# A change to a kernel

A Trainium2 kernel in raw Bass. Each change is traced through the code before it is run; then its result is given, and at the end why.

## The inputs

From the reference program:

~~~python
kernel_name = 'mk_adj_resnorm_d4_adj_128_c7d676'
~~~

The reference program's inputs, by name, type and shape:

~~~text
x: float32 [2708, 128]
adj: float32 [2708, 2708]
L0_gnn_W: float32 [128, 128]
L0_gnn_a: float32 [256, 1]
L1_gnn_W: float32 [128, 128]
L1_gnn_b: float32 [128]
L2_gnn_W: float32 [128, 128]
L2_gnn_a: float32 [64]
L3_gnn_msg_w: float32 [128, 256]
L3_gnn_msg_b: float32 [128]
L3_gnn_upd_w: float32 [128, 256]
L3_gnn_upd_b: float32 [128]
L3_gnn_ln_w: float32 [128]
L3_gnn_ln_b: float32 [128]
~~~

## The kernel

This version passes the check below. Parts that the changes do not touch are left out, as marked.

~~~python
from contextlib import ExitStack
import concourse.bass as bass
from concourse import mybir
F32 = mybir.dt.float32
BF16 = mybir.dt.bfloat16
I32 = mybir.dt.int32
U32 = mybir.dt.uint32
ALU = mybir.AluOpType
ACT = mybir.ActivationFunctionType
AX = mybir.AxisListType
P = 128
D = 128
HEADS, HD = 4, 32
SLOPE = 0.2
EPS = 1e-5
NEG_INF = 9.0e15
BANK = 512
NB = 22
# ... lines 19 to 32 stand in the diff
LISTED = EDGE + 128
EW = LISTED + 128
GROUPS2 = [(0, 4), (4, 4), (8, 4), (12, 4), (16, 3), (19, 2), (21, 1)]
QUEUE3 = 6
# ... lines 37 to 51 left out
class Steps:
    def __init__(self, eng, sem, per_call=0, always=None):
        self.eng, self.sem, self.per_call, self.always = eng, sem, per_call, always
        self.base, self.count = 0, 0
    def call(self, n):
        assert self.count in (0, self.per_call), self.count
        self.base, self.count = n * self.per_call, 0
    def done(self, instruction, apart=False):
        instruction.then_inc(self.sem, 1)
        self.count += 1
        if apart:
            wait_apart(self.eng, self.always, [(self.sem, self.base + self.count)])
        else:
            self.eng.wait_ge(self.sem, self.base + self.count)
def build(nc, x, xT, adj, adjT, w0, w0T, a0, w1T, b1, w2, w2T, a2, wsT, wdT, msg_b, u1T, u2T, upd_b, ln_w, ln_b, out):
    N = x.shape[0]
    LAST = N - P * (NB - 1)
# ... lines 69 to 80 left out
    with ctx:
        def sb(name, shape, dt=F32, life=ctx):
            return life.enter_context(nc.sbuf_tensor(name, shape, dt))
        def sem(name):
            return ctx.enter_context(nc.semaphore(name))
        def flat(buffer, at, n, w):
            return buffer[:, :, :].rearrange("p a b -> p (a b)")[:, at:at + n * w].rearrange("p (n w) -> p n w", w=w)
        def rn(n):
            return P if n < NB - 1 else LAST
        chunks = [(c, min(BANK, N - c)) for c in range(0, N, BANK)]
        CH = len(chunks)
        def blocks_of(c):
            return list(range(4 * c, min(4 * c + 4, NB)))
        def mm(pe, dst, lhsT, rhs, start, stop):
            return pe.matmul(dst, lhsT, rhs, start=start, stop=stop, skip_group_check=True)
        ident, ones = sb("ident", [P, P]), sb("ones", [P, P])
        others, before = sb("others", [P, P]), sb("before", [P, P])
        owned = sb("owned", [P, NB])
        iota = sb("iota", [P, CAP * P])
# ... lines 100 to 108 stand in the diff
        b1_b, b3_b = sb("b1_b", [P, D]), sb("b3_b", [P, 2 * D])
        lnw_b, lnb_b = sb("lnw_b", [P, D]), sb("lnb_b", [P, D])
        wa_sum, thr = sb("wa_sum", [P, 1]), sb("thr", [P, 1])
        flag = sb("flag", [P, 1], I32)
        X = sb("X", [P, NB, D])
        hwu = sb("hwu", [P, NB, W2])
        edges = sb("edges", [P, NB, 2 * SEGS * 8])
        lrow = sb("lrow", [P, NB])
# ... lines 117 to 125 stand in the diff
        gsum = sb("gsum", [P, 2])
        nmx0 = sb("nmx0", [P, 1])
        wts = sb("wts", [P, 3, NB])
        dinv = sb("dinv", [P, 2, NB])
        rz0 = sb("rz0", [P, 2, NB])
# ... lines 131 to 143 left out
        life = ExitStack()
        ring = sb("ring", [P, RING, N], life=life)
        binT = sb("binT", [P, 2, N], BF16, life=life)
        rows = sb("rows", [P, ROWS, N], life=life)
        xT_s = sb("xT_s", [P, NB * D], life=life)
        accT = sb("accT", [P, 2, BANK], life=life)
        tt = sb("tt", [P, 2, 4, D], life=life)
        xcT = sb("xcT", [P, 2, BANK], life=life)
        V64 = sb("V64", [P, 2, SEGS * 8], life=life)
        I64 = sb("I64", [P, 2, SEGS * 8], U32, life=life)
        pos8 = sb("pos8", [P, 2, 8], U32, life=life)
        j64 = sb("j64", [P, SEGS * 8], life=life)
        look = sb("look", [P, TOP, SEGS * 8], life=life)
        found = sb("found", [P, TOP], life=life)
# ... lines 158 to 164 stand in the diff
        layer2_life = ExitStack()
# ... lines 166 to 180 stand in the diff
        ownL = sb("ownL", [P, 2, CAP, D], life=life)
        entry, erow = sb("entry", [P, 11, CAP, 2], life=life), sb("erow", [P, 11, CAP], life=life)
        IO = sb("IO", [P, 11, CAP], I32, life=life)
        life.close()
        life = ExitStack()
# ... lines 186 to 209 left out
        GP = PAIRS
# ... lines 211 to 213 left out
        ps = ctx.enter_context(nc.psum_tensor("ps", [P, 8 * BANK], F32))
        def bank(b, at=0, width=BANK):
            return ps[:, b * BANK + at:b * BANK + at + width]
# ... lines 217 to 229 left out
        s_w, s_x, s_w2, s_diag, s_xl = sem("s_w"), sem("s_x"), sem("s_w2"), sem("s_diag"), sem("s_xl")
        s_ring = [sem(f"s_ring{b}") for b in range(RING)]
        s_rows = [sem(f"s_rows{b}") for b in range(ROWS)]
        s_later = [sem(f"s_later{b}") for b in range(ROWS)]
        s_n2, s_n3, s_out = sem("s_n2"), sem("s_n3"), [sem("s_out_a"), sem("s_out_b")]
# ... lines 235 to 253 stand in the diff
        o_look, o_ix, o_g = sem("o_look"), sem("o_ix"), sem("o_g")
        s_bad, s_flag = sem("s_bad"), sem("s_flag")
# ... lines 256 to 273 left out
        def layer1_io(sp, r):
            for h in range(2):
                sp.dma_start(own1_all[:, h::2, :],
                             bass.AP(own1.tensor, rows_of(0, h) * O1, [[O1, P], [PAIR * O1, PAIRS], [1, O1]])).then_inc(s_o1a, 16)
            for g in range(2):
                sp.wait_ge(s_p2c, 8 * r + 4 * g + 4)
                for t_, table, w, stored in ((n2t, near2, W2, s_st2), (o2t, own2, O2, s_st2o)):
                    for h in range(2):
                        n = g * GP + (g * GP + h) % 2
                        count = len(range(n, (g + 1) * GP, 2))
# ... lines 284 to 289 left out
        def layer1_act(act, r):
            for at, m in chunks:
                act.activation(g_xT[:, at:at + m], ps[:, at:at + m], ACT.Copy).then_inc(s_yc, 1)
            for g in range(2):
                act.wait_ge(s_mvg, 2 * r + g + 1)
                act.activation(stdg[:, g * GP:(g + 1) * GP], mvg[:, g * GP:(g + 1) * GP, 1], ACT.Sqrt,
                               bias=eps[:, 0:1]).then_inc(s_sg, 1)
# ... lines 297 to 299 left out
                act.activation(x2T[:, :, :], yps(g), ACT.Copy).then_inc(s_x2c, 1)
                for c, (q, m) in enumerate(threes):
# ... lines 302 to 305 left out
                    act.activation(o2t[:, n:n + m, D:O2], src[:, :, W2:W2 + HEADS], ACT.Copy).then_inc(s_p2c, 1)
        def layer1_pe(pe, r):
            pe.wait_ge(s_yc, len(chunks) * (r + 1))
# ... lines 309 to 376 left out
        def general_sp(sp):
# ... lines 378 to 384 left out
            def first(n, it, h):
                sp.dma_start(grows[:, 0, 0:N], adj[bass.ds(rows_of(it, h), P), :]).then_inc(g_in[1], 16)
# ... lines 387 to 396 left out
            def turns(n, l, table, w):
                def one(m, at, K):
                    sp.dma_start(G[:, 0:K, 0:w], table[bass.ds(at, K), :].partition_broadcast(P)).then_inc(g_rows[l], 16)
                    apart(sp, (g_prod[l], m + 1))
                every_turn(sp, n, one)
            def layer0(n, it, h):
                start = rows_of(it, h)
                sp.dma_start(grows[:, 0, 0:N], adj[bass.ds(start, P), :]).then_inc(g_in[0], 16)
# ... lines 405 to 448 left out
        def general_act(act):
# ... lines 450 to 464 left out
            def layer2(n, it, h):
                for c in range(HEADS):
                    act.wait_ge(g_dve[2], head_step(n, c, 3))
                    act.activation(grows[:, c, 0:N], grows[:, c, 0:N], ACT.Exp, bias=gnmx[:, c:c + 1],
                                   accum_out=Z[:, c:c + 1]).then_inc(g_act[2], 1)
# ... lines 470 to 487 left out
        def general_pe(pe):
# ... lines 489 to 508 left out
            def layer0(n, it, h):
# ... lines 510 to 514 left out
                mm(pe, prj[:, 0:D], xTb[:, :], w1T_s[:, :], True, True).then_inc(g_pe[0], 1)
# ... lines 516 to 521 left out
            def layer2(n, it, h):
                pe.wait_ge(g_dve[2], head_step(n, HEADS - 1, 3))
# ... lines 524 to 527 left out
                mm(pe, prj[:, 0:3 * D], xTb[:, :], w3c[:, :], True, True).then_inc(g_pe[2], 1)
            every_block(pe, layer2)
            def layer3(n, it, h):
# ... lines 531 to 533 left out
                mm(pe, prj[:, 0:D], xTb[:, :], u2T_s[:, :], True, True).then_inc(g_pe[3], 1)
            every_block(pe, layer3)
        def general_dve(dve):
            dve.wait_ge(g_wa, 1)
            dve.memset(zero[:, :], 0.0).then_inc(g_was, 1)
            dve.tensor_copy(wa1[:, :], ps[:, 0:2]).then_inc(g_was, 1)
            dve.wait_ge(g_was, 2)
            for half in range(2):
                dve.tensor_scalar(wag[:, half, :], ones[:, :], wa1[:, half:half + 1], None, ALU.mult).then_inc(g_wac, 1)
# ... lines 543 to 605 left out
            dve.wait_ge(g_st[2], 16 * 3 * HEADS)
            d2 = Steps(dve, g_dve[2], DVE2["table"], s_const)
            def layer2(n, it, h):
# ... lines 609 to 613 left out
                for c in range(HEADS):
                    dve.wait_ge(g_sj, n * (16 * HEADS) + 16 * (c + 1))
# ... lines 616 to 635 left out
                dve.wait_ge(g_st[2], n * 32 + (16 * 3 * HEADS + 32))
            every_block(dve, layer2)
            d3 = Steps(dve, g_dve[3], DVE3["out"], s_const)
            def layer3(n, it, h):
# ... lines 640 to 656 left out
                d3.done(dve.tensor_scalar(t[:, :], t[:, :], gmv[:, 0:1], grstd[:, 0:1], ALU.subtract, ALU.mult))
# ... lines 658 to 661 left out
                dve.wait_ge(g_act[3], step(n, ACT3, "std2"))
                d3.done(dve.reciprocal(grstd[:, :], gstd[:, 0:1]))
# ... lines 664 to 685 stand in the diff
        MAIN0 = NB - TAIL
        MAIN1 = NB - TAIL1
# ... lines 688 to 692 left out
        def turn3(n):
            return 2 * (n // 2) + pair3(n // 2).index(n)
        def first_slot(n):
            return 0 if n < NB - 1 else TOP
        past2 = [16 * count for first, count in GROUPS2] + [0]
        @block.sync
# ... lines 699 to 728 stand in the diff
                load_ring(j)
            for c in range(CH):
                blocks = blocks_of(c)
                sp.wait_ge(c_pr, c + 1)
                full = [n for n in blocks if n < NB - 1]
                sp.dma_start(bass.AP(near2f.tensor, blocks[0] * P * D, [[D, P], [P * D, len(full)], [1, D]]),
                             hwu[:, blocks[0]:blocks[0] + len(full), 0:D]).then_inc(s_n2, 16)
                if NB - 1 in blocks:
                    sp.dma_start(near2f[P * (NB - 1):N, :], hwu[0:LAST, NB - 1, 0:D]).then_inc(s_n2, 16)
            for g, (first, count) in enumerate(GROUPS2):
                sp.wait_ge(c_d, g + 1)
                if first < NB - 1:
                    sp.dma_start(bass.AP(near3.tensor, first * P * D, [[D, P], [P * D, count], [1, D]]),
                                 pd3[:, first:first + count, 0:D]).then_inc(s_n3, 16)
                else:
                    sp.dma_start(near3[P * (NB - 1):N, :], pd3[0:LAST, NB - 1, 0:D]).then_inc(s_n3, 16)
# ... lines 745 to 753 left out
        def _(pool):
# ... lines 755 to 768 left out
            pool.wait_ge(v_set, 1)
# ... lines 770 to 786 left out
            def gather(dst, table, index, signal):
                pool.indirect_dma_start(out=dst, out_offset=None, in_=table,
                                        in_offset=bass.IndirectOffsetOnAxis(ap=index, axis=0), engine_sem=o_g).then_inc(signal, 16)
            for dst, src in [(w2c[:, 0:D], w2), (w2T_s, w2T), (w1T_s[:, :], w1T), (w3c[:, 0:D], wdT),
# ... lines 791 to 794 left out
                pool.dma_start(dst, src).then_inc(s_w2, 16)
            for c in range(2):
                for g in range(HEADS):
                    pool.dma_start(a2_s[HD * g:HD * g + HD, HEADS * c + g:HEADS * c + g + 1],
                                   a2[HD * c:HD * c + HD].rearrange("(d a) -> d a", a=1)).then_inc(s_w2, 16)
# ... lines 800 to 814 stand in the diff
                                           posf[0:r, n, :].unsqueeze(2).broadcast_to([r, TOP, SEGS * 8]), ALU.subtract))
                lk.done(pool.tensor_scalar(look[0:r, :, :], look[0:r, :, :], 0.0, None, ALU.is_equal))
                lk.done(pool.tensor_tensor(look[0:r, :, :], look[0:r, :, :],
                                           edges[0:r, n, 0:SEGS * 8].unsqueeze(1).broadcast_to([r, TOP, SEGS * 8]), ALU.mult))
# ... lines 819 to 828 left out
            for g in range(NG3):
# ... lines 830 to 834 left out
                for n in range(2 * g, min(2 * g + 2, NB - 1)):
# ... lines 836 to 839 left out
                    for k in range(TOP):
                        gather(G3[0:rn(n), n % QUEUE3, k, :], near3[:, :], IX[0:rn(n), n, k:k + 1], s_g[n % QUEUE3])
        @block.scalar
        def _(act):
            act.wait_ge(v_set, 1)
            for g in range(8):
# ... lines 846 to 862 stand in the diff
            act.wait_ge(s_near, 32)
            def scale_hw(p):
                j = NB - 1 - p
                act.activation(hwu[0:rn(j), j, 0:D], hwu[0:rn(j), j, 0:D], ACT.Copy, scale=wts[0:rn(j), 0, j:j + 1]).then_inc(c_hws, 1)
            def sign0(p):
                j = NB - 1 - p
                act.wait_ge(s_ring[j % RING], in_layer0(j))
                if p >= 2:
                    act.wait_ge(p_z, p - 1)
                act.activation(binT[0:rn(j), p % 2, :], ring[0:rn(j), j % RING, :], ACT.Sign).then_inc(c_sg, 1)
# ... lines 873 to 878 left out
            def acc_copy(past, c, func):
# ... lines 880 to 883 left out
                act.activation(accT[:, c % 2, 0:m], ps[:, at:at + m], func).then_inc(c_acc, 1)
            def deviations(past, c):
                b = blocks_of(c)
                act.wait_ge(v_mv, past + c + 1)
                act.activation(std[:, b[0]:b[-1] + 1], mv[:, b[0]:b[-1] + 1, 1], ACT.Sqrt, bias=eps[:, 0:1]).then_inc(c_std, 1)
            def normal(past, c):
                act.wait_ge(v_nm, past + c + 1)
                for q, n in enumerate(blocks_of(c)):
                    last = act.activation(X[0:rn(n), n, :], tt[0:rn(n), c % 2, q, :], ACT.Identity, bias=nmr[0:rn(n), n:n + 1],
                                          scale=rstd[0:rn(n), n:n + 1])
                last.then_inc(c_x, 1)
            def transposed_copy(past, c, free, per_chunk):
                act.wait_ge(p_xT, past + c + 1)
                if c >= 2:
                    act.wait_ge(free, per_chunk * (c - 1))
                m = chunks[c][1]
# ... lines 900 to 926 stand in the diff
                    projected1(s - 4)
                if 0 <= s - 2 < CH:
                    deviations(0, s - 2)
                    normal(0, s - 2)
# ... lines 931 to 938 stand in the diff
                act.activation(binT[0:rn(j), j % 2, :], ring[0:rn(j), j % RING, :], ACT.Relu, scale=-1.0,
                               accum_out=negs[0:rn(j), j:j + 1]).then_inc(c_neg, 1)
# ... lines 941 to 959 left out
            def deviations2(g):
                first, count = GROUPS2[g]
                b = slice(first, first + count)
                act.wait_ge(v_mv, 2 * CH + g + 1)
                act.activation(std[:, b], mv[:, b, 1], ACT.Sqrt, bias=eps[:, 0:1]).then_inc(c_std, 1)
            deviations2(0)
            for g, (first, count) in enumerate(GROUPS2):
# ... lines 967 to 969 left out
                act.activation(x3T[:, :, :].rearrange("p n d -> p (n d)")[:, first * P:first * P + m], bank(2 + g % 2, 0, m),
                               ACT.Copy).then_inc(c_xT, 1)
# ... lines 972 to 974 left out
                act.activation(pd3[0:r, b, 0:D], bank(g % 2, 0, count * D)[0:r, :].rearrange("p (q w) -> p q w", w=D),
                               ACT.Copy).then_inc(c_d, 1)
            act.wait_ge(v_win, 1)
            act.activation(slot_weights, T8[:, :, :], ACT.Copy).then_inc(c_slots, 1)
# ... lines 979 to 985 left out
            def aggregated(g):
# ... lines 987 to 989 left out
                act.activation(aggS[:, g % 2, 0:P + rn(2 * g + 1)], bank(SUMS, 0, P + rn(2 * g + 1)), ACT.Copy).then_inc(c_aggS, 1)
# ... lines 991 to 995 left out
            def deviations3(g, first=0, last=2):
                for k in range(first, last):
                    act.wait_ge(v_mv, 2 * CH + len(GROUPS2) + 2 * g + k + 1)
                    act.activation(std[:, 2 * g:2 * g + 2], mv[:, 2 * g:2 * g + 2, 1], ACT.Sqrt, bias=eps[:, 0:1]).then_inc(c_std, 1)
# ... lines 1000 to 1013 left out
        def _(pe):
            pe.wait_ge(s_w, 16 * 3)
# ... lines 1016 to 1041 stand in the diff
            pe.wait_ge(v_e, 3)
            mm(pe, bank(7, P, 2), ones[0:2, :], gm[0:2, 0:2], True, True).then_inc(p_gm, 1)
            def share0(j, c):
                at, m = chunks[c]
# ... lines 1046 to 1055 stand in the diff
                j = NB - 1 - p
                pe.wait_ge(c_hws, p + 1)
                pe.wait_ge(s_ring[j % RING], in_layer0(j))
                for c in range(CH):
                    last = share0(j, c)
                last.then_inc(p_l0, 1)
                if p == 0:
                    pe.wait_ge(v_w3, 1)
# ... lines 1064 to 1066 left out
            def tail0(c):
                for j in range(TAIL - 1, -1, -1):
                    if c == 0:
                        pe.wait_ge(c_hws, NB - j)
                        pe.wait_ge(s_ring[j % RING], in_layer0(j))
# ... lines 1072 to 1083 left out
            def project1(c):
# ... lines 1085 to 1089 left out
                last.then_inc(p_hw1, 1)
# ... lines 1091 to 1097 left out
            def shares1_until(k):
                pe.wait_ge(c_hw1, k + 1)
                for j in range(min(4 * k + 4, RING - 1)):
# ... lines 1101 to 1104 left out
                    if k == CH - 1:
                        last.then_inc(p_l1, 1)
            for s in range(SLOTS):
                if s < CH:
# ... lines 1109 to 1122 stand in the diff
                    by_columns(0, s - 2)
                if 0 <= s - 3 < CH:
                    project1(s - 3)
                if 0 <= s - 4 < CH - 1:
                    shares1_until(s - 4)
# ... lines 1128 to 1135 stand in the diff
            def tail1(c):
                for j in range(MAIN1, NB):
                    if c == 0:
                        pe.wait_ge(s_ring[j % RING], in_layer1(j))
# ... lines 1140 to 1160 left out
            mm(pe, bank(7, NB, NB), ones[:, :], rank[:, 1, :], True, True).then_inc(p_rank, 1)
# ... lines 1162 to 1217 left out
            def aggregate(n):
                r = rn(n)
                pe.wait_ge(v_agg, turn3(n) + 1)
                mm(pe, bank(SUMS, n % 2 * P, r), agg[0:r, n % 2, :], ident[0:r, 0:r], False, turn3(n) % 2 == 1).then_inc(p_agg, 1)
# ... lines 1222 to 1244 left out
            mm(pe, prj[:, 0:1], ones[:, :], bads[:, :], True, True).then_inc(s_bad, 1)
# ... lines 1246 to 1249 left out
        def _(dve):
            few = Steps(dve, v_few)
            dve.memset(a2_s[:, :], 0.0)
            dve.memset(ones[:, :], 1.0)
            dve.memset(eps[:, :], EPS).then_inc(s_const, 1)
            dve.memset(edges[:, :, :], 0.0)
# ... lines 1256 to 1267 stand in the diff
            dve.memset(bad[:, :], 0.0)
# ... lines 1269 to 1287 stand in the diff
                dve.wait_ge(v_max, n * SEGS + s + 1)
# ... lines 1289 to 1298 stand in the diff
                if s:
                    places_of(n, s - 1)
            def extract_rest(n):
                r = rn(n)
                V, places8 = V64[0:r, n % 2, :], pos8[0:r, n % 2, :]
                places_of(n, SEGS - 1).then_inc(v_row, 1)
# ... lines 1305 to 1311 stand in the diff
                    dve.match_replace(edges[0:r, n, SEGS * 8:2 * SEGS * 8], T8[0:r, n, :], V, 0.0)
                else:
                    dve.tensor_copy(edges[0:r, n, SEGS * 8:2 * SEGS * 8], V)
                dve.tensor_tensor(edges[0:r, n, 0:SEGS * 8], I64[0:r, n % 2, :], offs[0:r, :], ALU.add)
                dve.tensor_copy(posf[0:r, n, :], places8[:, 0:TOP]).then_inc(v_pos, 1)
            def extract(first, last):
                for piece in range(first, last):
                    n, s = divmod(piece, SEGS + 1)
                    if s < SEGS:
                        extract_segment(n, s)
# ... lines 1322 to 1341 stand in the diff
            dve.wait_ge(p_gm, 1)
            dve.tensor_reduce(gm[0:2, 2:3], bank(7, 0, P)[0:2, :], AX.X, ALU.max).then_inc(v_e, 1)
            dve.wait_ge(v_e, 2)
            dve.tensor_scalar(gm[0:2, 0:2], ident[0:2, 0:2], gm[0:2, 2:3], None, ALU.mult).then_inc(v_e, 1)
            dve.wait_ge(p_gm, 2)
            dve.tensor_scalar(nmx0[:, :], bank(7, P, 1), -1.0, None, ALU.mult).then_inc(v_e, 1)
            dve.tensor_copy(gsum[:, :], bank(7, P, 2))
            dve.wait_ge(c_w, 1)
            few.done(dve.tensor_copy(w3[:, :, 0], wts[:, 0, :]))
            few.done(dve.tensor_tensor(wts[:, 1, :], wts[:, 0, :], w3[:, :, 0], ALU.subtract))
# ... lines 1352 to 1367 stand in the diff
                few.done(last)
                for q, n in enumerate(blocks_of(c)):
                    last = dve.bn_aggr(mv[0:rn(n), n, :], st6[0:rn(n), q, :])
                last.then_inc(v_mv, 1)
            def scales(past, c):
                b = slice(blocks_of(c)[0], blocks_of(c)[-1] + 1)
                dve.wait_ge(c_std, past + c + 1)
                few.done(dve.reciprocal(rstd[:, b], std[:, b]))
                dve.scalar_tensor_tensor(out=nmr[:, b], in0=mv[:, b, 0], scalar=-1.0, in1=rstd[:, b], op0=ALU.mult,
# ... lines 1377 to 1384 stand in the diff
                if c >= 2:
                    dve.wait_ge(c_x, c - 1)
                for q, n in enumerate(blocks_of(c)):
                    r = rn(n)
                    last = dve.scalar_tensor_tensor(out=tt[0:r, c % 2, q, :], in0=bank(c, q * D, D)[0:r, :], scalar=rz0[0:r, 1, n:n + 1],
                                                    in1=X[0:r, n, :], op0=ALU.mult, op1=ALU.add)
                few.done(last)
                stats(c)
                scales(0, c)
# ... lines 1394 to 1405 stand in the diff
                if c >= 2:
                    dve.wait_ge(c_x, CH + c - 1)
                for q, n in enumerate(blocks_of(c)):
                    r = rn(n)
                    last = dve.scalar_tensor_tensor(out=tt[0:r, c % 2, q, :], in0=bank(c, q * D, D)[0:r, :], scalar=dinv[0:r, 1, n:n + 1],
                                                    in1=X[0:r, n, :], op0=ALU.mult, op1=ALU.add)
# ... lines 1412 to 1414 left out
            dve.wait_ge(v_pos, NB)
# ... lines 1416 to 1422 left out
            dve.tensor_tensor(rank[:, 1, 1:NB], rank[:, 0, 1:NB], rank[:, 0, 0:NB - 1], ALU.subtract).then_inc(v_rank, 1)
            dve.wait_ge(s_diag, 32)
# ... lines 1425 to 1433 left out
            dve.wait_ge(p_l1, MAIN1)
# ... lines 1435 to 1446 left out
            def normal2(g, first, count):
                r, b = rn(first), slice(first, first + count)
                dve.wait_ge(s_g[g], 16 * count)
# ... lines 1450 to 1505 left out
            def update(g):
                b = slice(2 * g, 2 * g + 2)
                dve.wait_ge(c_h, g + 1)
                dve.tensor_tensor(t3[:, :, :], hh[:, :, :], X[:, b, :], ALU.add).then_inc(v_h, 1)
# ... lines 1510 to 1524 left out
            def checks():
# ... lines 1526 to 1542 left out
                dve.tensor_reduce(bads[:, :], bad[:, :], AX.X, ALU.add).then_inc(s_bad, 1)
            def own_parts(q):
# ... lines 1545 to 1547 left out
                for first, m, r in [(b[0], 4, P)] if q < CH - 1 else [(b[0], 1, P), (b[1], 1, LAST)]:
                    n, to = slice(first, first + m), at + (first - b[0]) * 2 * D
# ... lines 1550 to 1624 left out
    D = a["x"].shape[1]
# ... lines 1626 to 1644 left out
~~~

## The check

Each version is built for the chip and then run in the instruction-level simulator with its race detector on. The run must end, and the outputs must be finite and agree with the reference within bounds. A version can fail by a data race, a semaphore race, a deadlock, NaN or inf, wrong values, a read of memory that it has not written, or a refusal by the build. The simulator fills memory that was never written with NaN and refuses most reads of bytes that still belong to an earlier tile.

## Change 1, to the kernel above

~~~diff
--- before.py
+++ after.py
@@ -19,14 +19,11 @@
 SEGS = 8
 SEG = 340
 W2 = D + HEADS
-RING = 8
+RING = 9
 ROWS = 2
-EARLY = 4
-FIRST = 5
-AHEAD = 15
-LATE = 14
+AHEAD = 11
 TAIL = 7
-TAIL1 = 6
+TAIL1 = 5
 TOP = 7
 CAP = 4
 EDGE = 2 * 64 + 65
@@ -100,9 +97,10 @@
         places = sb("places", [P, SEGS * 8])
         offs = sb("offs", [P, SEGS * 8])
         ecol = sb("ecol", [P, CAP])
-        selz = sb("selz", [P, 4])
+        wa_s, wa_all = sb("wa_s", [P, 1]), sb("wa_all", [P, P])
+        blank = sb("blank", [P, P], BF16)
         eps = sb("eps", [P, 1])
-        w0T_s, w0a, w1T_s = sb("w0T_s", [P, D]), sb("w0a", [P, D + 1]), sb("w1T_s", [P, D])
+        w0T_s, w0_s, w1T_s = sb("w0T_s", [P, D]), sb("w0_s", [P, D]), sb("w1T_s", [P, D])
         w2c = sb("w2c", [P, D + 2 * HEADS])
         a0_s, a2_s = sb("a0_s", [P, 1]), sb("a2_s", [P, 2 * HEADS])
         w3c, u2T_s = sb("w3c", [P, 3 * D]), sb("u2T_s", [P, D])
@@ -117,9 +115,7 @@
         T8, diag = sb("T8", [P, NB, 8]), sb("diag", [P, NB])
         IX = sb("IX", [P, NB, TOP], I32)
         posf = sb("posf", [P, NB, TOP])
-        uf = sb("uf", [P, 2, NB])
-        u3 = sb("u3", [P, NB, 4], BF16)
-        w3 = sb("w3", [P, NB, 32], BF16)
+        w3 = sb("w3", [P, NB, 4], BF16)
         zd = sb("zd", [P, NB, 2])
         ee = sb("ee", [P, 2, NB])
         emx, gm = sb("emx", [P, 2]), sb("gm", [2, 3])
@@ -158,7 +154,6 @@
         life.close()
         hw1 = xT_s[:, :].rearrange("p (n d) -> p n d", d=D)
         w2T_s = accT[:, 0, 0:D]
-        zsb = xcT
         life = ExitStack()
         pd3 = sb("pd3", [P, NB, D], life=life)
         x3T = sb("x3T", [P, NB, P], life=life)
@@ -166,15 +161,19 @@
         G2 = sb("G2", [P, NB, D], life=layer2_life)
         sum2 = sb("sum2", [P, 2, 4, D], life=layer2_life)
         layer2_life.close()
-        G3 = sb("G3", [P, QUEUE3, TOP + 1, D], life=life)
         Go = sb("Go", [P, 2, CAP, D], life=life)
         agg = sb("agg", [P, 2, D], life=life)
         msgo, aggS = sb("msgo", [P, 2, CAP, D], life=life), sb("aggS", [P, 2, 2 * P], life=life)
         hh, xb = sb("hh", [P, 2, D], life=life), sb("xb", [P, 2, D], life=life)
         t3, yo = sb("t3", [P, 2, D], life=life), sb("yo", [P, 2, 2, D], life=life)
         A = sb("A", [P, CAP, 2 * P], life=life)
+        sb("to_ring_4", [P, 4 * N - 2 * NB * D - 40 * D], life=life)
         E2 = sb("E2", [P, NB, EW], life=life)
-        more = sb("more", [P, 2, NB, SEGS * 8], life=life)
+        G3 = sb("G3", [P, QUEUE3, TOP + 1, D], life=life)
+        sb("to_rows", [P, (RING + 1) * N - 4 * N - NB * EW - QUEUE3 * (TOP + 1) * D], life=life)
+        ranks_life = ExitStack()
+        more = sb("more", [P, 2, NB, SEGS * 8], life=ranks_life)
+        ranks_life.close()
         M = sb("M", [P, MSLOTS, CAP * P], life=life)
         Mh = sb("Mh", [P, 2, CAP * P], life=life)
         listed = sb("listed", [P, CAP, EDGE], life=life)
@@ -235,19 +234,19 @@
         s_g = [sem(f"s_g{b}") for b in range(8)]
         s_go = [sem("s_go_a"), sem("s_go_b")]
         k_set = sem("k_set")
-        (p_wa, p_hw, p_e, p_ecol, p_gm, p_w2a) = (sem("p_wa"), sem("p_hw"), sem("p_e"), sem("p_ecol"),
-                                                              sem("p_gm"), sem("p_w2a"))
-        p_l0, p_z, p_sum, p_hw1, p_l1 = sem("p_l0"), sem("p_z"), sem("p_sum"), sem("p_hw1"), sem("p_l1")
+        p_wa, p_hw, p_u, p_gm, p_w2a = sem("p_wa"), sem("p_hw"), sem("p_u"), sem("p_gm"), sem("p_w2a")
+        p_l0, p_z, p_hw1, p_l1 = sem("p_l0"), sem("p_z"), sem("p_hw1"), sem("p_l1")
         p_tail, p_t, p_xT, p_pr = sem("p_tail"), sem("p_t"), sem("p_xT"), sem("p_pr")
         p_rank, p_list, p_d = sem("p_rank"), sem("p_list"), sem("p_d")
         p_agg, p_opre, p_sums, p_nf = sem("p_agg"), sem("p_opre"), sem("p_sums"), sem("p_nf")
-        c_hw, c_sg, c_w, c_hws, c_zs = sem("c_hw"), sem("c_sg"), sem("c_w"), sem("c_hws"), sem("c_zs")
+        c_hw, c_rs, c_sg, c_w, c_hws = sem("c_hw"), sem("c_rs"), sem("c_sg"), sem("c_w"), sem("c_hws")
         c_acc, c_std, c_x, c_xT, c_hw1, c_pr = sem("c_acc"), sem("c_std"), sem("c_x"), sem("c_xT"), sem("c_hw1"), sem("c_pr")
         c_neg, c_dinv, c_d = sem("c_neg"), sem("c_dinv"), sem("c_d")
         c_slots = sem("c_slots")
         c_msg, c_msgo, c_aggS, c_h = sem("c_msg"), sem("c_msgo"), sem("c_aggS"), sem("c_h")
-        v_few, v_set, v_wa, v_u3, v_w2a, v_e, v_w3 = (sem("v_few"), sem("v_set"), sem("v_wa"), sem("v_u3"), sem("v_w2a"),
-                                                      sem("v_e"), sem("v_w3"))
+        v_few, v_set, v_wa, v_score, v_w2a, v_e, v_w3 = (sem("v_few"), sem("v_set"), sem("v_wa"), sem("v_score"), sem("v_w2a"),
+                                                         sem("v_e"), sem("v_w3"))
+        v_xz = sem("v_xz")
         v_max, v_row, v_pos, v_rs, v_mv, v_nm = sem("v_max"), sem("v_row"), sem("v_pos"), sem("v_rs"), sem("v_mv"), sem("v_nm")
         v_rank, v_M, v_list, v_A, v_win, v_x3 = sem("v_rank"), sem("v_M"), sem("v_list"), sem("v_A"), sem("v_win"), sem("v_x3")
         v_h, v_out, v_s, v_pre, v_agg, v_opre = sem("v_h"), sem("v_out"), sem("v_s"), sem("v_pre"), sem("v_agg"), sem("v_opre")
@@ -664,22 +663,24 @@
                 d3.done(dve.tensor_scalar(yt[:, :], t[:, :], gmv[:, 0:1], grstd[:, 0:1], ALU.subtract, ALU.mult))
                 dve.wait_ge(g_st[3], n * 16 + 16)
             every_block(dve, layer3)
-        loads_a = [len(range(b, NB, RING)) for b in range(RING)]
-        loads_0 = [len(range(b, NB - RING, RING)) for b in range(RING)]
-        def in_first(j):
-            return 16 * (j // RING + 1)
+        ORDER = list(range(ROWS)) + [NB - 1] + list(range(ROWS, NB - 1))
+        RINGED = NB - ROWS
+        def slot(q):
+            return (NB - 1 + RINGED - q) % RING
+        def landed(q):
+            return 16 * (q // RING + 1)
         def in_layer0(j):
-            b = j % RING
-            if j >= NB - RING:
-                return 16 * loads_a[b]
-            return 16 * (loads_a[b] + len(range(j, NB - RING, RING)))
+            return landed(RINGED + NB - 1 - j)
+        loads_0 = [len([q for q in range(RINGED + NB) if slot(q) == b]) for b in range(RING)]
         def in_layer1(j):
-            b = j % RING
-            return 16 * (loads_a[b] + loads_0[b] + j // RING)
+            return 16 * (loads_0[j % RING] + j // RING)
         def in_rows(n):
             return 16 * (n // ROWS + 1)
-        def quarter(c):
-            return slice(32 * (c % 4), 32 * (c % 4) + 32), 6 + c // 4
+        def in_pass(k):
+            n, q = ORDER[k], k - ROWS
+            if q < 0:
+                return n, rows[0:rn(n), k, 0:N], s_rows[k], 16
+            return n, ring[0:rn(n), slot(q), :], s_ring[slot(q)], landed(q)
         def own_columns(n):
             return slice(n * P, n * P + rn(n))
         SLOTS = CH + 4
@@ -699,30 +700,32 @@
         def _(sp):
             sp.dma_start(w0T_s[:, :], w0T).then_inc(s_w, 16)
             sp.dma_start(a0_s[:, :], a0[0:D, :]).then_inc(s_w, 16)
-            sp.dma_start(w0a[:, 0:D], w0).then_inc(s_w, 16)
+            sp.dma_start(w0_s[:, :], w0).then_inc(s_w, 16)
             sp.dma_start(xT_s[:, 0:N], xT).then_inc(s_x, 16)
             def load_ring(j):
                 sp.dma_start(ring[0:rn(j), j % RING, :], adjT[j * P:j * P + rn(j), :]).then_inc(s_ring[j % RING], 16)
-            def load_rows(n):
-                if n >= ROWS:
-                    sp.wait_ge(v_row, n - ROWS + 1)
-                sp.dma_start(rows[0:rn(n), n % ROWS, :], adj[n * P:n * P + rn(n), :]).then_inc(s_rows[n % ROWS], 16)
-            for j in range(NB):
-                if j >= RING:
-                    sp.wait_ge(c_sg, j - RING + 1)
-                load_ring(j)
-                if j in (1, 4, 9, 13):
-                    load_rows((1, 4, 9, 13).index(j))
-                if j == NB - 8:
+            for k in range(NB):
+                n, at, landing, _ = in_pass(k)
+                if k >= ROWS + RING:
+                    sp.wait_ge(v_score, k - RING + 1)
+                    sp.wait_ge(c_rs, k - RING + 1)
+                sp.dma_start(at, adj[n * P:n * P + rn(n), :]).then_inc(landing, 16)
+                if k == ROWS + RING:
                     sp.wait_ge(c_hw, 8)
                     sp.dma_start(bass.AP(near0.tensor, 0, [[D, P], [P * D, NB - 1], [1, D]]), hwu[:, 0:NB - 1, 0:D]).then_inc(s_near, 16)
                     sp.dma_start(near0[P * (NB - 1):N, :], hwu[0:LAST, NB - 1, 0:D]).then_inc(s_near, 16)
-            sp.dma_start(X[:, 0:NB - 1, :], bass.AP(x.tensor, 0, [[D, P], [P * D, NB - 1], [1, D]])).then_inc(s_xl, 16)
-            sp.dma_start(X[0:LAST, NB - 1, :], x[P * (NB - 1):N, :]).then_inc(s_xl, 16)
-            for p in range(NB - RING):
-                sp.wait_ge(p_l0, p + 1)
-                sp.wait_ge(c_sg, NB + p + 1)
-                load_ring(NB - RING - 1 - p)
+            for p in range(NB):
+                if p < RING:
+                    sp.wait_ge(v_score, NB + p - RING + 1)
+                    sp.wait_ge(c_rs, NB + p - RING + 1)
+                else:
+                    sp.wait_ge(p_l0, p - RING + 1)
+                    sp.wait_ge(c_sg, p - RING + 1)
+                load_ring(NB - 1 - p)
+                if p == RING - 1:
+                    sp.wait_ge(v_xz, 1)
+                    sp.dma_start(X[:, 0:NB - 1, :], bass.AP(x.tensor, 0, [[D, P], [P * D, NB - 1], [1, D]])).then_inc(s_xl, 16)
+                    sp.dma_start(X[0:LAST, NB - 1, :], x[P * (NB - 1):N, :]).then_inc(s_xl, 16)
             for j in range(RING, NB):
                 sp.wait_ge(p_l1, j - RING + 1)
                 sp.wait_ge(c_neg, j - RING + 1)
@@ -800,15 +803,11 @@
             pool.memset(found[:, :], 0.0)
             for n in range(NB):
                 r = rn(n)
-                if n + ROWS < EARLY:
-                    pool.wait_ge(v_pos, n + 1)
-                elif n + ROWS < NB:
+                if n + ROWS < NB:
                     pool.wait_ge(v_row, n + 1)
                     pool.dma_start(rows[0:rn(n + ROWS), n % ROWS, :],
                                    adj[(n + ROWS) * P:(n + ROWS) * P + rn(n + ROWS), :]).then_inc(s_later[n % ROWS], 16)
-                    pool.wait_ge(v_pos, n + 1)
-                else:
-                    pool.wait_ge(v_pos, n + 1)
+                pool.wait_ge(v_pos, n + 1)
                 lk = Steps(pool, o_look)
                 lk.base = n * 9
                 lk.done(pool.tensor_tensor(look[0:r, :, :], places[0:r, :].unsqueeze(1).broadcast_to([r, TOP, SEGS * 8]),
@@ -846,17 +845,19 @@
                 act.wait_ge(p_hw, g + 1)
                 n = 3 * g
                 m, r = (3, P) if g < 7 else (1, LAST)
-                act.activation(hwu[0:r, n:n + m, 0:D + 1], bank(6 + g % 2, 0, m * (D + 1))[0:r, :].rearrange("p (q w) -> p q w", w=D + 1),
+                act.activation(hwu[0:r, n:n + m, 0:D], bank(6 + g % 2, 0, m * D)[0:r, :].rearrange("p (q w) -> p q w", w=D),
                                ACT.Copy).then_inc(c_hw, 1)
-            for j in range(NB):
-                act.wait_ge(s_ring[j % RING], in_first(j))
-                if j >= 2:
-                    act.wait_ge(p_e, j - 1)
-                act.activation(binT[0:rn(j), j % 2, :], ring[0:rn(j), j % RING, :], ACT.Sign).then_inc(c_sg, 1)
-            act.dma_start(diag[:, 0:NB - 1], bass.AP(adj.tensor, 0, [[N + 1, P], [P * (N + 1), NB - 1], [1, 1]]),
-                          allow_slow_non_contiguous=True).then_inc(s_diag, 16)
-            act.dma_start(diag[0:LAST, NB - 1:NB], bass.AP(adj.tensor, P * (NB - 1) * (N + 1), [[N + 1, LAST], [1, 1]]),
-                          allow_slow_non_contiguous=True).then_inc(s_diag, 16)
+            for k in range(NB):
+                n, at, landing, count = in_pass(k)
+                if k:
+                    act.wait_ge(c_rs, k)
+                act.wait_ge(landing, count)
+                act.activation(xT_s[0:rn(n), 0:N], at, ACT.Relu, accum_out=dinv[0:rn(n), 0, n:n + 1]).then_inc(c_rs, 1)
+                if k == 4:
+                    act.dma_start(diag[:, 0:NB - 1], bass.AP(adj.tensor, 0, [[N + 1, P], [P * (N + 1), NB - 1], [1, 1]]),
+                                  allow_slow_non_contiguous=True).then_inc(s_diag, 16)
+                    act.dma_start(diag[0:LAST, NB - 1:NB], bass.AP(adj.tensor, P * (NB - 1) * (N + 1), [[N + 1, LAST], [1, 1]]),
+                                  allow_slow_non_contiguous=True).then_inc(s_diag, 16)
             act.wait_ge(v_e, 4)
             act.activation(wts[:, 0, :], ee[:, 0, :], ACT.Exp, bias=nmx0[:, 0:1]).then_inc(c_w, 1)
             act.wait_ge(c_w, 1)
@@ -900,27 +901,14 @@
                 act.activation(xcT[:, c % 2, 0:m], bank(c, 0, m), ACT.Copy).then_inc(c_xT, 1)
             def projected1(c):
                 act.wait_ge(p_hw1, c + 1)
-                act.wait_ge(v_rs, 2)
+                act.wait_ge(v_rs, 1)
                 for q, n in enumerate(blocks_of(c)):
-                    scale = dinv[0:rn(n), 1, n:n + 1] if n < AHEAD else 1.0
-                    last = act.activation(hw1[0:rn(n), n, :], bank(c, q * D, D)[0:rn(n), :], ACT.Copy, scale=scale)
-                last.then_inc(c_hw1, 1)
-            def scaled_late():
-                act.wait_ge(v_rs, 3)
-                act.activation(dinv[:, 0, AHEAD:NB], dinv[:, 0, AHEAD:NB], ACT.Sqrt, bias=ones[:, 0:1]).then_inc(c_dinv, 1)
-                act.wait_ge(v_rs, 4)
-                act.wait_ge(c_hw1, CH)
-                for n in range(AHEAD, NB):
-                    last = act.activation(hw1[0:rn(n), n, :], hw1[0:rn(n), n, :], ACT.Copy, scale=dinv[0:rn(n), 1, n:n + 1])
+                    last = act.activation(hw1[0:rn(n), n, :], bank(c, q * D, D)[0:rn(n), :], ACT.Copy, scale=dinv[0:rn(n), 1, n:n + 1])
                 last.then_inc(c_hw1, 1)
             for s in range(SLOTS):
                 if s == 0:
-                    act.wait_ge(p_z, NB)
-                    act.activation(zsb[:, 0, :], bank(6), ACT.Copy).then_inc(c_zs, 1)
-                    act.activation(zsb[0:32, 1, :], bank(7)[0:32, :], ACT.Copy).then_inc(c_zs, 1)
-                    act.activation(zsb[32:64, 1, 0:chunks[5][1]], bank(7, 0, chunks[5][1])[32:64, :], ACT.Copy).then_inc(c_zs, 1)
-                    act.wait_ge(v_rs, 1)
-                    act.activation(dinv[:, 0, 0:AHEAD], dinv[:, 0, 0:AHEAD], ACT.Sqrt, bias=ones[:, 0:1]).then_inc(c_dinv, 1)
+                    act.wait_ge(c_rs, NB)
+                    act.activation(dinv[:, 0, :], dinv[:, 0, :], ACT.Sqrt, bias=ones[:, 0:1]).then_inc(c_dinv, 1)
                 if 0 <= s - 3 < CH:
                     transposed_copy(0, s - 3, p_hw1, 1)
                 if 0 <= s - 4 < CH:
@@ -931,8 +919,6 @@
                 if s < CH:
                     acc_copy(0, s, ACT.Copy)
             for j in range(NB):
-                if j == LATE:
-                    scaled_late()
                 act.wait_ge(s_ring[j % RING], in_layer1(j))
                 if j >= 2:
                     act.wait_ge(c_neg, j - 1)
@@ -1016,26 +1002,22 @@
             mm(pe, bank(6, 0, 1), w0T_s[:, :], a0_s[:, :], True, True).then_inc(p_wa, 1)
             pe.wait_ge(v_wa, 1)
             pe.wait_ge(s_x, 16)
+            for at, m in chunks:
+                last = mm(pe, ps[:, at:at + m], wa_all[:, :], xT_s[:, at:at + m], True, True)
+            last.then_inc(p_u, 1)
             for g in range(8):
                 if g >= 2:
                     pe.wait_ge(c_hw, g - 1)
                 for q, n in enumerate(range(3 * g, min(3 * g + 3, NB))):
-                    last = mm(pe, bank(6 + g % 2, q * (D + 1), D + 1)[0:rn(n), :], xT_s[:, own_columns(n)], w0a[:, :], True, True)
+                    last = mm(pe, bank(6 + g % 2, q * D, D)[0:rn(n), :], xT_s[:, own_columns(n)], w0_s[:, :], True, True)
                 last.then_inc(p_hw, 1)
             pe.wait_ge(v_set, 1)
-            zeros = w3[:, 0:4, :].rearrange("p n w -> p (n w)")
-            mm(pe, bank(0, 0, 4 * NB), zeros, zeros[:, 0:4 * NB], True, False)
-            pe.wait_ge(v_u3, 1)
-            for j in range(NB):
-                pe.wait_ge(c_sg, j + 1)
-                for i in range(NB):
-                    last = mm(pe, bank(0, 4 * i, 4)[0:rn(i), :], binT[0:rn(j), j % 2, i * P:i * P + rn(i)], u3[0:rn(j), j, :], False, j == NB - 1)
-                last.then_inc(p_e if j < NB - 1 else p_ecol, 1)
-                if j == 8:
-                    pe.wait_ge(s_w2, 16 * 20)
-                    mm(pe, bank(7, 0, 2 * HEADS), w2T_s, a2_s[:, :], True, True).then_inc(p_w2a, 1)
-                    pe.wait_ge(v_w2a, 2)
-                    mm(pe, bank(7, 8, 1), ones[:, :], wa_sum[:, :], True, True).then_inc(p_w2a, 1)
+            pe.wait_ge(c_hw, 8)
+            mm(pe, bank(6, 0, 4 * NB), blank[:, :], blank[:, 0:4 * NB], True, False)
+            pe.wait_ge(s_w2, 16 * 20)
+            mm(pe, bank(7, 0, 2 * HEADS), w2T_s, a2_s[:, :], True, True).then_inc(p_w2a, 1)
+            pe.wait_ge(v_w2a, 2)
+            mm(pe, bank(7, 8, 1), ones[:, :], wa_sum[:, :], True, True).then_inc(p_w2a, 1)
             pe.wait_ge(k_set, 16)
             pe.wait_ge(v_e, 1)
             mm(pe, bank(7, 0, P)[0:2, :], emx[:, :], ident[:, :], True, True).then_inc(p_gm, 1)
@@ -1046,10 +1028,10 @@
                 return mm(pe, ps[:, at:at + m], hwu[0:rn(j), j, 0:D], ring[0:rn(j), j % RING, at:at + m], j == NB - 1, j == 0)
             def weight_sums(p):
                 j = NB - 1 - p
-                pe.wait_ge(c_sg, NB + p + 1)
-                for c, (at, m) in enumerate(chunks):
-                    to, b = quarter(c)
-                    last = mm(pe, bank(b, 0, m)[to, :], w3[0:rn(j), j, :], binT[0:rn(j), p % 2, at:at + m], p == 0, p == NB - 1)
+                pe.wait_ge(c_sg, p + 1)
+                for i in range(NB):
+                    last = mm(pe, bank(6, 4 * i, 4)[0:rn(i), :], binT[0:rn(j), p % 2, i * P:i * P + rn(i)], w3[0:rn(j), j, :],
+                              False, p == NB - 1)
                 last.then_inc(p_z, 1)
             issued = 0
             for p in range(MAIN0):
@@ -1109,14 +1091,6 @@
                     tail0(s)
                 if s == 0:
                     assert issued == NB
-                    pe.wait_ge(c_zs, 3)
-                    for b in range(4):
-                        mm(pe, bank(7, 0, 16).rearrange("p (q b) -> p b q", b=4)[:, b, :], zsb[:, 0, b * P:(b + 1) * P], selz[:, :],
-                           True, True)
-                        q = 2 if b < 2 else 1
-                        last = mm(pe, bank(7, 16, 8).rearrange("p (q b) -> p b q", b=4)[:, b, 0:q], zsb[0:64, 1, b * P:(b + 1) * P],
-                                  selz[0:64, 0:q], True, True)
-                    last.then_inc(p_sum, 1)
                 if 0 <= s - 1 < CH:
                     sums_by_rows(0, s - 1)
                 if 0 <= s - 2 < CH:
@@ -1128,8 +1102,6 @@
             shares1_until(CH - 1)
             for j in range(RING - 1, MAIN1):
                 pe.wait_ge(s_ring[j % RING], in_layer1(j))
-                if j == AHEAD:
-                    pe.wait_ge(c_hw1, CH + 1)
                 for c in range(CH):
                     last = share1(j, c)
                 last.then_inc(p_l1, 1)
@@ -1256,12 +1228,9 @@
             dve.memset(T8[:, :, :], 0.0)
             dve.memset(diag[:, :], 0.0)
             dve.memset(IX[:, NB - 1, :], 0)
-            dve.memset(selz[:, :], 0.0)
-            dve.memset(zsb[:, :, :], 0.0)
-            dve.memset(w3[:, :, :], 0.0)
-            dve.memset(u3[:, :, 3], 1.0)
+            dve.memset(blank[:, :], 0.0)
+            dve.memset(w3[:, :, 3], 1.0)
             dve.memset(hwu[:, NB - 1, :], 0.0)
-            dve.memset(X[:, NB - 1, :], 0.0)
             dve.memset(negs[:, :], 0.0)
             dve.memset(cnt[:, :], 0.0)
             dve.memset(mv[:, :, :], 0.0)
@@ -1269,19 +1238,34 @@
             dve.memset(zd[:, NB - 1, :], 0.0)
             dve.memset(dinv[:, :, :], 0.0).then_inc(v_set, 1)
             dve.wait_ge(v_set, 1)
-            for q in range(4):
-                dve.memset(selz[32 * q:32 * q + 32, q:q + 1], 1.0)
             dve.memset(T8[:, NB - 1, 0:1], 1.0).then_inc(v_set, 1)
             dve.wait_ge(p_wa, 1)
-            dve.wait_ge(s_w, 48)
-            dve.tensor_copy(w0a[:, D:D + 1], bank(6, 0, 1)).then_inc(v_wa, 1)
+            few.done(dve.tensor_copy(wa_s[:, :], bank(6, 0, 1)))
+            dve.tensor_scalar(wa_all[:, :], ones[:, :], wa_s[:, 0:1], None, ALU.mult).then_inc(v_wa, 1)
             dve.wait_ge(k_set, 16)
-            dve.wait_ge(c_hw, 8)
-            few.done(dve.tensor_copy(u3[:, :, 0], hwu[:, :, D]))
-            few.done(dve.tensor_tensor(uf[:, 0, :], hwu[:, :, D], u3[:, :, 0], ALU.subtract))
-            few.done(dve.tensor_copy(u3[:, :, 1], uf[:, 0, :]))
-            few.done(dve.tensor_tensor(uf[:, 1, :], uf[:, 0, :], u3[:, :, 1], ALU.subtract))
-            dve.tensor_copy(u3[:, :, 2], uf[:, 1, :]).then_inc(v_u3, 1)
+            u_all = ps[:, 0:N]
+            unused = X[:, :, :].rearrange("p n d -> p (n d)")[:, 0:N]
+            def folded_weights():
+                dve.wait_ge(p_w2a, 1)
+                dve.tensor_copy(w2c[:, D:D + 2 * HEADS], bank(7, 0, 2 * HEADS)).then_inc(v_w2a, 1)
+                dve.tensor_reduce(wa_sum[:, :], bank(7, 0, 2 * HEADS), AX.X, ALU.add, apply_absolute_value=True).then_inc(v_w2a, 1)
+                dve.wait_ge(p_w2a, 2)
+                dve.tensor_scalar(thr[:, :], bank(7, 8, 1), 24 * HD ** -0.5 * 1e-9, 5e-7, ALU.mult, ALU.add)
+            def scores(k):
+                n, at, landing, count = in_pass(k)
+                r = rn(n)
+                if k:
+                    dve.wait_ge(v_score, k)
+                if n == NB - 1:
+                    few.done(dve.tensor_copy(zd[:, n, 0:1], zd[:, 0, 0:1]))
+                dve.wait_ge(landing, count)
+                dve.scalar_tensor_tensor(out=unused[0:r, :], in0=at, scalar=0.0, in1=u_all[0:r, :], op0=ALU.is_gt, op1=ALU.mult,
+                                         accum_out=zd[0:r, n, 0:1]).then_inc(v_score, 1)
+            dve.wait_ge(p_u, 1)
+            for k in range(NB):
+                scores(k)
+                if k == NB - 6:
+                    folded_weights()
             def segment(n, s):
                 return rows[0:rn(n), n % ROWS, s * SEG:min((s + 1) * SEG, N)]
             def places_of(n, s):
@@ -1289,10 +1273,10 @@
                 return dve.max_index(I64[0:rn(n), n % 2, 8 * s:8 * s + 8], V64[0:rn(n), n % 2, 8 * s:8 * s + 8], segment(n, s))
             def extract_segment(n, s):
                 if s == 0:
-                    if n < EARLY:
-                        dve.wait_ge(s_rows[n % ROWS], in_rows(n))
+                    if n < ROWS:
+                        dve.wait_ge(c_rs, n + 1)
                     else:
-                        dve.wait_ge(s_later[n % ROWS], in_rows(n - EARLY))
+                        dve.wait_ge(s_later[n % ROWS], in_rows(n - ROWS))
                     own = rows[0:rn(n), n % ROWS, own_columns(n)]
                     few.done(dve.tensor_tensor(own, own, others[0:rn(n), 0:rn(n)], ALU.mult))
                 dve.max(V64[0:rn(n), n % 2, 8 * s:8 * s + 8], segment(n, s)).then_inc(v_max, 1)
@@ -1305,7 +1289,6 @@
                 few.done(dve.max(T8[0:r, n, :], V))
                 dve.scalar_tensor_tensor(out=j64[0:r, :], in0=V, scalar=0.0, in1=ones[0:r, 0:SEGS * 8], op0=ALU.is_gt, op1=ALU.mult,
                                          accum_out=cnt[0:r, n:n + 1])
-                dve.tensor_reduce(dinv[0:r, 0, n:n + 1], V, AX.X, ALU.add)
                 few.done(dve.max_index(places8, T8[0:r, n, :], V))
                 few.done(dve.memset(T8[0:r, n, TOP:8], -1.0))
                 if n < NB - 1:
@@ -1322,20 +1305,7 @@
                     else:
                         extract_rest(n)
             BLOCK = SEGS + 1
-            extract(0, BLOCK)
-            dve.wait_ge(p_w2a, 1)
-            dve.tensor_copy(w2c[:, D:D + 2 * HEADS], bank(7, 0, 2 * HEADS)).then_inc(v_w2a, 1)
-            dve.tensor_reduce(wa_sum[:, :], bank(7, 0, 2 * HEADS), AX.X, ALU.add, apply_absolute_value=True).then_inc(v_w2a, 1)
-            dve.wait_ge(p_w2a, 2)
-            dve.tensor_scalar(thr[:, :], bank(7, 8, 1), 24 * HD ** -0.5 * 1e-9, 5e-7, ALU.mult, ALU.add)
-            extract(BLOCK, FIRST * BLOCK)
-            dve.wait_ge(p_ecol, 1)
-            quads = bank(0, 0, 4 * NB).rearrange("p (n w) -> p n w", w=4)
-            dve.tensor_reduce(zd[:, 0:NB - 1, 0], quads[:, 0:NB - 1, 0:3], AX.X, ALU.add)
-            few.done(dve.tensor_reduce(zd[:, NB - 1:NB, 0], quads[:, 0:1, 0:3], AX.X, ALU.add))
-            dve.tensor_copy(zd[:, 0:NB - 1, 1], quads[:, 0:NB - 1, 3])
-            dve.tensor_copy(zd[0:LAST, NB - 1, 1:2], quads[0:LAST, NB - 1, 3:4])
-            few.done(dve.tensor_reduce(zd[0:LAST, NB - 1:NB, 0], quads[0:LAST, NB - 1:NB, 0:3], AX.X, ALU.add))
+            dve.wait_ge(v_score, NB)
             few.done(dve.scalar_tensor_tensor(out=ee[:, 0, :], in0=zd[:, :, 0], scalar=SLOPE, in1=zd[:, :, 0], op0=ALU.mult, op1=ALU.max))
             few.done(dve.tensor_scalar(ee[:, 1, :], ee[:, 0, :], -1.0, None, ALU.mult))
             dve.tensor_reduce(emx[:, :], ee[:, :, :], AX.X, ALU.max).then_inc(v_e, 1)
@@ -1352,16 +1322,9 @@
             few.done(dve.tensor_copy(w3[:, :, 1], wts[:, 1, :]))
             few.done(dve.tensor_tensor(wts[:, 2, :], wts[:, 1, :], w3[:, :, 1], ALU.subtract))
             dve.tensor_copy(w3[:, :, 2], wts[:, 2, :]).then_inc(v_w3, 1)
+            dve.memset(X[:, NB - 1, :], 0.0).then_inc(v_xz, 1)
             at0 = AHEAD * BLOCK
-            extract(FIRST * BLOCK, at0)
-            def row_sums(blocks):
-                dve.tensor_tensor(dinv[:, 0, blocks], dinv[:, 0, blocks], diag[:, blocks], ALU.add).then_inc(v_rs, 1)
-            def row_scales(blocks, k):
-                dve.wait_ge(c_dinv, k)
-                dve.reciprocal(dinv[:, 1, blocks], dinv[:, 0, blocks]).then_inc(v_rs, 1)
-            dve.wait_ge(s_diag, 32)
-            dve.wait_ge(v_pos, AHEAD)
-            row_sums(slice(0, AHEAD))
+            extract(0, at0)
             def stats(c):
                 for q, n in enumerate(blocks_of(c)):
                     last = dve.bn_stats(st6[0:rn(n), q, :], tt[0:rn(n), c % 2, q, :])
@@ -1377,8 +1340,11 @@
                                          op1=ALU.mult).then_inc(v_nm, 1)
             def after_layer0(c):
                 if c == 0:
-                    dve.wait_ge(p_sum, 1)
-                    few.done(dve.tensor_scalar(rz0[:, 0, :], bank(7, 0, NB), 1e-30, None, ALU.max))
+                    dve.wait_ge(p_z, NB)
+                    quads = bank(6, 0, 4 * NB).rearrange("p (n w) -> p n w", w=4)
+                    few.done(dve.tensor_reduce(rz0[:, 0, :], quads[:, :, 0:3], AX.X, ALU.add))
+                    dve.tensor_copy(zd[:, :, 1], quads[:, :, 3])
+                    few.done(dve.tensor_scalar(rz0[:, 0, :], rz0[:, 0, :], 1e-30, None, ALU.max))
                     few.done(dve.reciprocal(rz0[:, 1, :], rz0[:, 0, :]))
                     dve.wait_ge(s_xl, 32)
                 dve.wait_ge(p_t, c + 1)
@@ -1394,12 +1360,10 @@
             for c in range(CH):
                 after_layer0(c)
                 if c == 0:
-                    row_scales(slice(0, AHEAD), 1)
+                    dve.wait_ge(c_dinv, 1)
+                    dve.reciprocal(dinv[:, 1, :], dinv[:, 0, :]).then_inc(v_rs, 1)
                 extract(at0 + 3 * c, at0 + 3 * c + 3)
             extract(at0 + 3 * CH, NB * BLOCK)
-            dve.wait_ge(v_pos, NB)
-            row_sums(slice(AHEAD, NB))
-            row_scales(slice(AHEAD, NB), 2)
             def after_layer1(c):
                 dve.wait_ge(p_t, CH + c + 1)
                 dve.wait_ge(c_x, CH)
~~~

### Trace

1. Hunks in order.
- Constants: RING 8 to 9, AHEAD 15 to 11, TAIL1 6 to 5; EARLY, FIRST and LATE go.
- Tensors: `wa_s`, `wa_all`, `blank`, `w0_s` added; `selz`, `w0a`, `uf`, `u3`, `zsb` removed; `w3` becomes [P,NB,4].
- Second-life layout: `to_ring_4`, E2, G3, `to_rows`, `more` under M.
- Semaphores: `p_u`, `c_rs`, `v_score`, `v_xz` in; `p_e`, `p_ecol`, `p_sum`, `c_zs`, `v_u3` out.
- `in_pass`, `slot`, `landed`; SP loads; pool row loads; ACT row-sum pass into `xT_s`; single `dinv` scaling.
- PE: broadcast scores in banks 0-5, weight sums in bank 6.
- DVE: `scores`, later extraction, X used as scratch.

2. Ring slots. NB=22, RINGED=20 and `slot(q)` is (41-q)%9. Layer 0 block j has q=41-j, hence slot j%9, as `load_ring` uses. One slot recurs every nine q, so load number q//9+1 matches `landed`. First-pass reuse at k=11 (q=9) replaces q=0, k=2, and the waits are `v_score>=3` and `c_rs>=3`. At k=21 the old user is k=12 and the waits ask for 13.

3. Layer 0 loads. p=0 is q=20, replacing q=11 (k=13); the wait is 14. p=8 replaces k=21 and waits for 22. p=9 replaces p=0 and waits `p_l0>=1`, `c_sg>=1`. p=21 asks for 13, below the 15 that the main loop gives. Layer 1 finds j=0..8 resident; j=9 waits `p_l1>=1`, `c_neg>=1`, and j=21 asks for 13. `loads_0` plus j//9 counts these. No ring semaphore can be met early, because a slot's next load follows the consumers of its last.

4. Could the row-sum pass destroy `xT_s` while PE needs it? ACT writes `xT_s[0:rn(n),0:N]` as scratch only after its eight `act.wait_ge(p_hw, g + 1)`. The `p_u` matmuls precede the last `p_hw`, and matmuls complete in program order. hw1 is written there later by ACT itself.

5. Rows. ACT and DVE both read rows slots 0 and 1 at k=0,1. DVE then multiplies its own columns in place, after `dve.wait_ge(c_rs, n + 1)`, which is right because ORDER starts 0,1. Pool loads block n+2 after `v_row>=n+1`; extraction of block m waits `in_rows(m-ROWS)`, 16 for m=2,3 and 160 for m=20,21. Ten loads fall on each parity, so these match.

6. Scores. `wa_all` repeats wa in each column, so each partition of banks 0-5 holds u. The `scalar_tensor_tensor` has one SBUF and one PSUM tensor input, which VectorE allows; N is about 2700 columns, and the Trainium skill's advanced page says one instruction may read several PSUM banks. Partitions past LAST of block 21 come from the copy of `zd[:,0,0:1]` at k=2, after `v_score>=2`; `few.done` separates that copy from the accumulator write.

7. X scratch. All scores finish before `dve.wait_ge(v_score, NB)`; X block 21 is zeroed later and raises `v_xz`, which SP awaits before loading X. Could SP at p=8 wait for ever? `v_xz` needs `c_w`, which needs `v_e>=4`, and of SP's loads those need only ones already issued.

8. Banks 6 and 7. DVE copies wa from bank 6 before `v_wa`; PE writes there later. The blank matmul waits `c_hw>=8`, so ACT has left both banks. It zeroes 88 columns on all 128 partitions with start, and every weight sum accumulates with start False. Bank 7 starts do not reach bank 6. DVE reads the quads after `p_z>=NB`. Rows 20-127 of the last group are zero, hence finite after the 1e-30 maximum. Banks 0-5 are rewritten by share0 only after `c_hws`, which follows all scores.

9. Folded weights at k=16: DVE waits `p_w2a`, which needs `s_w2`, `c_hw` and `v_set`, none needing later scores in the lines shown. `v_w2a>=2` guards PE's next bank 7 write. Pool's lines before its weight loads are left out.

10. ACT's removed `p_z>=NB` wait: does layer 1 Relu overwrite binT before the last weight sums read it? PE asserts all are issued at s=0; ACT has waited `p_hw1` up to CH, later on PE's in-order stream. That orders it. The removed `zsb` fill is harmless: xcT[:, c%2, 0:m] is written whole.

11. dinv. Memset precedes `v_set`; ACT's accumulators fill rows, diagonal included, replacing top values plus diag. Sqrt waits `c_rs>=NB`, DVE reciprocal waits `c_dinv>=1`, `projected1` waits `v_rs>=1`, which is the only increment left. With all hw1 scaled at projection, the dropped `c_hw1>=CH+1` wait has nothing left to protect. Extraction pieces run 0-98, eighteen between chunks, then 117-197: complete.

12. Layout with N near 2708. pd3 and x3T take 5632 words, Go through A take 5120, the pad 4N-10752 (80): E2 begins at ring slot 4. E2 is 22*449=9878 words and ends before slot 8 (20710 against 21664). After `p_l1>=17`, j=13..16 in slots 4-7 are finished; tail1's j=17..21 sit in slots 8,0,1,2,3. So E2 avoids live blocks for PE. ACT's read of those slots is governed by lines that are left out. M begins at rows, 10N words; G3 reaches slot 8 and binT, but its gathers from near3 come after layer 2.

13. Does `more` collide with M? They share bytes at rows; the rank matmul `p_rank` follows tail1. M's writing lines are left out, so only the name `ranks_life` indicates its last use.

14. Space: the first life is about 156,700 bytes; printed permanent tensors add about 49,700, about 206,400 of about 212,800. Lines with the small statistics are left out, so the total cannot be closed; they appear to be per-block vectors, below the remaining about 6.4 KB.

15. Weighing: no printed line breaks an order or count. The riskiest new access is E2 over ring slots 4-7, closed for PE by `dve.wait_ge(p_l1, MAIN1)` with MAIN1=17. The remaining doubts are `more` under M and the unprinted space. The forecast is a pass.

Verdict before the run: it passes the check (chance of passing: 77 in 100).

### Result

The version passed the check.

## Why change 1 passed

A near version failed with a data race:

~~~text
RaceCondition: Single-core race (core 0)
WRITE(X) without proper synchronization with prior op WRITE(X) which is DVE instruction #20, but this WRITE is only synchronized with DVE instructions through #19.
Prior Instruction I-5078 : DVE TensorScalarPtr wait:S[s_rows0]>=16 out=[dt.float32@X_set:[[2816, 128], [1, 2708]], dt.float32@zd_set:[[44, 128], [1, 1]]] in=[dt.float32@rows_set:[[5416, 128], [1, 2708]], 0, dt.float32@ps_set:[[4096, 128], [1, 2708]]] op0=AluOpType.is_gt reverse0=False op1=AluOpType.mult reverse1=False apply_transpose=False is_tensor_scalar_addr=False is_scalar_tensor_tensor=True is_tensor_tensor_scan=False negate_second_output=False  update:S[v_score]++1
[cut]
~~~

From that version to this one:

~~~diff
--- before.py
+++ after.py
@@ -850,6 +850,8 @@
             for k in range(NB):
                 n, at, landing, count = in_pass(k)
+                if k:
+                    act.wait_ge(c_rs, k)
                 act.wait_ge(landing, count)
-                act.activation(binT[0:rn(n), 0, :], at, ACT.Relu, accum_out=dinv[0:rn(n), 0, n:n + 1]).then_inc(c_rs, 1)
+                act.activation(xT_s[0:rn(n), 0:N], at, ACT.Relu, accum_out=dinv[0:rn(n), 0, n:n + 1]).then_inc(c_rs, 1)
                 if k == 4:
                     act.dma_start(diag[:, 0:NB - 1], bass.AP(adj.tensor, 0, [[N + 1, P], [P * (N + 1), NB - 1], [1, 1]]),
@@ -1253,6 +1255,7 @@
                 n, at, landing, count = in_pass(k)
                 r = rn(n)
+                if k:
+                    dve.wait_ge(v_score, k)
                 if n == NB - 1:
-                    dve.wait_ge(v_score, 1)
                     few.done(dve.tensor_copy(zd[:, n, 0:1], zd[:, 0, 0:1]))
                 dve.wait_ge(landing, count)
~~~

The easiest place to break is the discarded output of the new passes. Each of the 22 `scores(k)` instructions writes the same scratch `unused`, a view of X. The landing wait differs from pass to pass and says nothing about the previous score. In this version `if k: dve.wait_ge(v_score, k)` puts each write behind the completion of the last.

Inside `scores`, the near version waited for `v_score` only at `n == NB - 1`, as `dve.wait_ge(v_score, 1)`. Its message names I-5078, a write of X waiting `S[s_rows0]>=16`, so k=0. A later write of X was synchronized with DVE through #19 only, while I-5078 is #20. The later instruction is cut, but only the k=1 score fits: there it waited only for its row, while all that DVE issues from k=2 on follows `dve.wait_ge(v_score, 1)`. The deciding rule follows from the message: for this checker, issue order on DVE does not order two writes of the same bytes.

ACT has the same pattern: every row-sum pass writes one scratch, and the near version lacked `act.wait_ge(c_rs, k)`. Likely that would be reported too; no printed run shows it.

In the printed code the scratch values are never used, and the later zeroing of block 21 follows `dve.wait_ge(v_score, NB)`. Either order of two score writes would therefore leave the results alone on a chip (not run).

The trace in hindsight. The forecast was right. The trace did not close the risk that the near version exposed: step 7 orders X after all scores, and step 4 orders `xT_s` after the projections, but neither asks what orders one scratch write against the next. The closing waits on `v_score` and `c_rs` go unmentioned for that purpose; step 6 uses only the k=2 case, for the `zd` copy. Recounted, the ring slots and waits, the 160 for blocks 20 and 21, pieces 99 to 116, the 80-word pad and E2's end at 20710 words all hold. Steps 9, 12, 13 and 14 rested partly on left-out lines. The pass settles for this checker that `more` under M raised no error and that the space fits.

To carry over. When a loop on DVE or ACT gains an instruction whose full output is thrown away into one fixed scratch buffer, check that a wait or an explicit drain puts each trip behind the previous trip's completion, even on the same engine and even if only the accumulator is used.
